# Moving the ones rows of the key buffers to another engine and retiming several stages of the static schedule (first-batch normalisation, row-max transpose, output reduction, tail)

A Trainium2 kernel in raw Bass, reviewed for correctness before it was run.

## The reference

~~~python
import numpy as np
import jax
import jax.numpy as jnp
def _softmax(x, axis=-1):
    return jax.nn.softmax(x, axis=axis)
def _gelu(x):
    return jax.nn.gelu(x, approximate=True)
def _silu(x):
    return jax.nn.silu(x)
def _sigmoid(x):
    return jax.nn.sigmoid(x)
def _layernorm(x, axis=-1, eps=1e-05):
    m = jnp.mean(x, axis=axis, keepdims=True)
    v = jnp.var(x, axis=axis, keepdims=True)
    return (x - m) / jnp.sqrt(v + eps)
def _scatter_add(tgt, idx, src, axis=0):
    return tgt.at[idx].add(src)
def _segment_sum(src, seg, n):
    return jax.ops.segment_sum(src, seg, n)
kernel_name = 'mk_sandwich_d1_jaxref_r4_8cb6d6'
def setup_inputs(seed: int=0):
    np.random.seed(seed)
    _w = jnp.asarray
    def _L0_attn_setup():
        import jax, jax.numpy as jnp
        import numpy as np
        B, S, H, NH, MRP = (4, 256, 256, 16, 64)
        DK = H // NH
        VOCAB = 2 * MRP + 1
        def _rel_idx(seq_len):
            r = jnp.arange(seq_len)
            dist = r[None, :] - r[:, None]
            return jnp.clip(dist, -MRP, MRP) + MRP
        key = jax.random.key(seed)
        ks = jax.random.split(key, 12)
        sc = 1.0 / np.sqrt(H)
        inp = {'x': jax.random.normal(ks[0], (B, S, H), jnp.float32), 'mask': jnp.ones((B, S), jnp.int32), 'Wq': jax.random.normal(ks[1], (H, H), jnp.float32) * sc, 'bq': jnp.zeros((H,), jnp.float32), 'Wk': jax.random.normal(ks[2], (H, H), jnp.float32) * sc, 'bk': jnp.zeros((H,), jnp.float32), 'Wv': jax.random.normal(ks[3], (H, H), jnp.float32) * sc, 'bv': jnp.zeros((H,), jnp.float32), 'Wo': jax.random.normal(ks[4], (H, H), jnp.float32) * sc, 'bo': jnp.zeros((H,), jnp.float32), 'embK': jax.random.normal(ks[5], (VOCAB, DK), jnp.float32), 'embV': jax.random.normal(ks[6], (VOCAB, DK), jnp.float32)}
        return inp
    _L0_attn_in = _L0_attn_setup()
    def _L0_ffn_setup():
        import jax, jax.numpy as jnp
        import numpy as np
        THRESH_FACTOR = 0.7
        def ternary_quantize(w):
            delta = THRESH_FACTOR * jnp.mean(jnp.abs(w))
            return jnp.where(w > delta, 1.0, jnp.where(w < -delta, -1.0, 0.0)).astype(w.dtype)
        key = jax.random.key(seed)
        k1, k2, k3 = jax.random.split(key, 3)
        B, S, D_IN, D_OUT = (8, 1024, 256, 256)
        inp = {'input': jax.random.normal(k1, (B, S, D_IN), dtype=jnp.float32), 'weight': jax.random.normal(k2, (D_OUT, D_IN), dtype=jnp.float32) * (1.0 / np.sqrt(D_IN)), 'alpha': jnp.ones((1,), dtype=jnp.float32), 'bias': jax.random.normal(k3, (D_OUT,), dtype=jnp.float32) * (1.0 / np.sqrt(D_IN))}
        return inp
    _L0_ffn_in = _L0_ffn_setup()
    _d = {'L0_attn_x': _L0_attn_in['x'], 'L0_attn_mask': _L0_attn_in['mask'], 'L0_attn_Wq': _L0_attn_in['Wq'], 'L0_attn_bq': _L0_attn_in['bq'], 'L0_attn_Wk': _L0_attn_in['Wk'], 'L0_attn_bk': _L0_attn_in['bk'], 'L0_attn_Wv': _L0_attn_in['Wv'], 'L0_attn_bv': _L0_attn_in['bv'], 'L0_attn_Wo': _L0_attn_in['Wo'], 'L0_attn_bo': _L0_attn_in['bo'], 'L0_attn_embK': _L0_attn_in['embK'], 'L0_attn_embV': _L0_attn_in['embV'], 'L0_ffn_weight': _L0_ffn_in['weight'], 'L0_ffn_alpha': _L0_ffn_in['alpha'], 'L0_ffn_bias': _L0_ffn_in['bias']}
    _x0 = _d['L0_attn_x']
    _d['L0_attn_x'] = jax.random.normal(jax.random.fold_in(jax.random.key(seed), 1), (8, 1024, 256), dtype=_x0.dtype)
    del _x0
    return _d
def reference(L0_attn_x, L0_attn_mask, L0_attn_Wq, L0_attn_bq, L0_attn_Wk, L0_attn_bk, L0_attn_Wv, L0_attn_bv, L0_attn_Wo, L0_attn_bo, L0_attn_embK, L0_attn_embV, L0_ffn_weight, L0_ffn_alpha, L0_ffn_bias):
    def _L0_attn_ref(x, mask, Wq, bq, Wk, bk, Wv, bv, Wo, bo, embK, embV):
        import jax, jax.numpy as jnp
        import numpy as np
        B, S, H, NH, MRP = (4, 256, 256, 16, 64)
        DK = H // NH
        VOCAB = 2 * MRP + 1
        def _rel_idx(seq_len):
            r = jnp.arange(seq_len)
            dist = r[None, :] - r[:, None]
            return jnp.clip(dist, -MRP, MRP) + MRP
        nb, seq_len, _ = x.shape
        idx = _rel_idx(seq_len)
        rk = embK[idx]
        rv = embV[idx]
        def proj(W, b):
            return (x @ W.T + b).reshape(nb, seq_len, NH, DK).transpose(0, 2, 1, 3)
        q = proj(Wq, bq)
        k = proj(Wk, bk)
        v = proj(Wv, bv)
        logits = jnp.einsum('bhqd,bhkd->bhqk', q, k) + jnp.einsum('bhqd,qkd->bhqk', q, rk)
        w = jax.nn.softmax(logits, axis=-1)
        out = jnp.einsum('bhqk,bhkd->bhqd', w, v) + jnp.einsum('bhqk,qkd->bhqd', w, rv)
        out = out.transpose(0, 2, 1, 3).reshape(nb, seq_len, NH * DK)
        return out @ Wo.T + bo
    def _L0_ffn_ref(input, weight, alpha, bias):
        import jax, jax.numpy as jnp
        import numpy as np
        THRESH_FACTOR = 0.7
        def ternary_quantize(w):
            delta = THRESH_FACTOR * jnp.mean(jnp.abs(w))
            return jnp.where(w > delta, 1.0, jnp.where(w < -delta, -1.0, 0.0)).astype(w.dtype)
        w_ternary = ternary_quantize(weight)
        w_eff = w_ternary * alpha
        out = jnp.einsum('bsd,od->bso', input, w_eff) + bias
        return out
    x = L0_attn_x
    x = x + _layernorm(_L0_attn_ref(_layernorm(x, axis=-1), L0_attn_mask, L0_attn_Wq, L0_attn_bq, L0_attn_Wk, L0_attn_bk, L0_attn_Wv, L0_attn_bv, L0_attn_Wo, L0_attn_bo, L0_attn_embK, L0_attn_embV), axis=-1)
    x = x + _layernorm(_L0_ffn_ref(_layernorm(x, axis=-1), L0_ffn_weight, L0_ffn_alpha, L0_ffn_bias), axis=-1)
    return x
_drawn_inputs = setup_inputs
def setup_inputs(seed=0):
    import zlib
    import numpy as np
    out = dict(_drawn_inputs(seed))
    spreads = {'L0_attn_bq': (0.0, 0.1),
     'L0_attn_bk': (0.0, 0.8),
     'L0_attn_bv': (0.0, 0.1),
     'L0_attn_bo': (0.0, 0.1)}
    factors = {'L0_ffn_bias': 8.0}
    for name, (base, spread) in spreads.items():
        noise = np.random.default_rng([zlib.crc32(name.encode()), seed]).standard_normal(out[name].shape)
        drawn = base * np.exp(spread * noise) if base else spread * noise
        out[name] = jnp.asarray(drawn.astype(out[name].dtype))
    for name, factor in factors.items():
        out[name] = (out[name] * factor).astype(out[name].dtype)
    return out
~~~

## The kernel before

This version passed the check below.

Parts that the change does not touch are left out, as marked.

~~~python
from contextlib import ExitStack
import numpy as np
import concourse.bass as bass
from concourse import mybir
F32 = mybir.dt.float32
BF16 = mybir.dt.bfloat16
I32 = mybir.dt.int32
ALU = mybir.AluOpType
ACT = mybir.ActivationFunctionType
AX = mybir.AxisListType
P = 128
B, S, H = 8, 1024, 256
NH, D, MRP = 16, 16, 64
VOCAB = 2 * MRP + 1
T = S // P
G = 2
HG = NH // G
STEPS = B * G * T
QPARTS = (0, 0, 0, 1, 1, 2)
KPARTS = (1, 0, 2, 0, 1, 0)
NB = len(QPARTS)
SPLIT = NB * D
FAR = SPLIT + 3
ROWS = FAR + 2
QDROWS = SPLIT + 6
CHUNK = 2
NCHUNK = T // CHUNK
CT = CHUNK * P
WIN = 2 * P
HALF = P // 2
FW, GW = P, HALF
PW = FW + GW
VW = D + 1
QG = 8
NQG = P // QG
NEAR = 3 * P
EXT = P + WIN - 1
EPS = 1e-5
LOWEST = -3.0e38
QRING, BRING, VRING = 4, 3, 3
class Sem:
    def __init__(self, handle):
        self.handle, self.value = handle, 0
    def up(self, n):
        self.value += n
        return (self, self.value)
class Queue:
    def __init__(self, done):
        self.items, self.done, self.seen = [], done, {}
    def wait(self, after):
        for sem, value in after:
            if self.seen.get(sem, 0) < value:
                self.seen[sem] = value
                self.items.append(lambda e, s=sem.handle, v=value: e.wait_ge(s, v))
    def do(self, f, after=(), signal=True):
        self.wait(after)
        if signal:
            tok = self.done.up(1)
            self.items.append(lambda e: f(e).then_inc(self.done.handle, 1))
            return tok
        self.items.append(f)
        return None
    def dma(self, out, in_, sem, after=()):
        self.wait(after)
        tok = sem.up(16)
        self.items.append(lambda e: e.dma_start(out, in_).then_inc(sem.handle, 16))
        return tok
    def run(self, engine):
        for f in self.items:
            f(engine)
def tile_layout(t):
    rest = [k for k in range(T) if abs(k - t) > 1]
    x = [k if 0 <= k < T else rest.pop(0) for k in (t - 1, t, t + 1)] + [rest.pop(0)]
    return x, rest
def score_pieces(t):
    first = max(P * t - HALF, 0)
    runs = []
    for c in range(0, S, HALF):
# ... lines 79 to 82 left out
        else:
            runs.append([c, k, HALF, side])
    return runs
def window(t):
    width = WIN if 0 < t < T - 1 else WIN - HALF
    return width, HALF if t == 0 else 0
def build(nc, a, out):
    ctx = ExitStack()
    with ctx:
        def sb(name, shape, dt=F32):
            return ctx.enter_context(nc.sbuf_tensor(name, shape, dt))
        def ps(name, cols):
            return ctx.enter_context(nc.psum_tensor(name, [P, cols], F32))
        def sem(name):
            return Sem(ctx.enter_context(nc.semaphore(name)))
# ... lines 98 to 109 left out
        farw = sb("farw", [P, 2, HG])
        partmask = sb("partmask", [SPLIT, 3])
        embk6 = sb("embk6", [SPLIT, VOCAB])
        bandtab = [sb(f"bandtab{i}", [SPLIT, PW], BF16) for i in range(2)]
        reltab = sb("reltab", [P, WIN, D])
        relbase = sb("relbase", [P, 2, D])
        small = sb("small", [P, 8])
        ks = [sb(f"ks{i}", [ROWS, HG, S], BF16) for i in range(2)]
        qs = [sb(f"qs{i}", [ROWS, 2, HG, P], BF16) for i in range(QRING)]
        ql, qr = ([q_[:, side] for q_ in qs] for side in range(2))
        vl = [sb(f"vl{i}", [P, T, HG, VW]) for i in range(VRING)]
# ... lines 121 to 148 left out
        qd = [nc.dram_tensor(f"qd{i}", [G, QDROWS, HG, S], BF16).ap() for i in range(2)]
        kd = [nc.dram_tensor(f"kd{i}", [G, SPLIT, HG, S], BF16).ap() for i in range(2)]
        BROW = HALF + PW + P
        bs = [nc.dram_tensor(f"bs{i}", [HG, P, BROW], F32) for i in range(2)]
        nmd = [nc.dram_tensor(f"nmd{i}", [2, HG, P], BF16) for i in range(2)]
        PE = Queue(sem("pe_done"))
        DVE = Queue(sem("dve_done"))
        ACTQ = Queue(sem("act_done"))
        POOL = Queue(sem("pool_done"))
        SP = Queue(sem("sp_done"))
# ... lines 159 to 165 left out
        s_bw, s_br = [sem(f"s_bw{i}") for i in range(2)], [sem(f"s_br{i}") for i in range(BRING)]
        s_xt, s_out = [sem(f"s_xt{i}") for i in range(2)], [sem(f"s_out{i}") for i in range(2)]
        cleared = POOL.do(lambda e: e.memset(band[0][:, 0:2, :], 0.0))
        xrow = a["x"].rearrange("(b c i p) h -> b c p i h", b=B, c=NCHUNK, i=CHUNK)
        x0_loaded = [SP.dma(attn[:, 0:CHUNK, :], xrow[0, 0], s_x0[0])]
        ident_loaded = SP.dma(ident[:], a["ident"], s_ident)
        for t_, n in ((wq, "WqT"), (wk, "WkT"), (wv, "WvT"), (bq, "bq"), (bk, "bk"),
                      (headmask, "headmask"), (kfar, "kfar")):
            src = a[n].rearrange("(i p) o -> p i o", p=P) if n.startswith("W") else a[n]
            SP.dma(t_[:], src, s_const)
        SP.dma(vb_raw, a["bv"].partition_broadcast(P), s_const)
        consts = SP.dma(vbase[:], a["efarV"].partition_broadcast(P), s_const)
        for c in range(1, NCHUNK):
            x0_loaded.append(SP.dma(attn[:, c * CHUNK:(c + 1) * CHUNK, :], xrow[0, c], s_x0[c]))
        for t_, n in ((wf, "WfT"), (wo, "WoT"), (relmask, "relmask"), (relsum, "relsum"), (partmask, "partmask"),
                      (embk6, "embk6")):
            src = a[n].rearrange("(i p) o -> p i o", p=P) if n.startswith("W") else a[n]
            tables = SP.dma(t_[:], src, s_table)
        for t_, n in ((bo, "bo"), (bf, "bf"), (alpha, "alpha"), (relbase, "relbase")):
            tables = SP.dma(t_[:], a[n].partition_broadcast(P), s_table)
        for i in range(2):
            zeroed = [SP.dma(bs[i].ap().rearrange("h p c -> p h c"),
                             band[0][:].rearrange("p h c -> p (h c)")[:, 0:BROW].rearrange("p (h c) -> p h c", h=1)
                             .broadcast_to([P, HG, BROW]), s_zero, [cleared])]
        ext = a["extV"]
        reltab_loaded = SP.dma(reltab[:].rearrange("p n d -> p (n d)"), bass.AP(ext.tensor, 0, [[D, P], [1, WIN * D]]), s_reltab)
        ones = ybuf[:, 0:P]
        ones_set = POOL.do(lambda e: e.memset(ones, 1.0))
        cleared = []
        oacc_zero = DVE.do(lambda e: e.memset(oacc[:], 0.0))
        vbase_ready = None
        for i in range(2):
            vbase_ready = POOL.do(lambda e, i=i: e.tensor_tensor(vbase[:, i, :], vbase[:, i, :], vb_raw, ALU.add),
                                  [consts])
        for i in range(2):
            farw_ready = DVE.do(lambda e, i=i: e.tensor_scalar(farw[:, i, :], headmask[:], kfar[:, i:i + 1], None,
                                                               ALU.mult), [consts])
        bank = {"n": 0, "held": None, "free": [oacc_zero, oacc_zero]}
        def small_bank():
            i = bank["n"] % 2
            if i == bank["held"]:
                i = 1 - i
            bank["n"] = i + 1
            return i, misc[i], bank["free"][i]
        def freed(i, tok):
            bank["free"][i] = tok
        tok = {}
        used = {"rowsT": [vbase_ready], "y": []}
        def set_k_ones(i):
            tok["k_ones", i] = DVE.do(lambda e: e.memset(ks[i][SPLIT:ROWS, :, :], 1.0))
        def set_v_ones():
            for t_ in vl + vr:
                tok["v_ones",] = POOL.do(lambda e, t_=t_: e.memset(t_[:, :, :, D:VW], 1.0))
        def make_tables():
            PE.wait([tables])
            for i, (n0, n1) in enumerate(((0, HALF + P), (HALF + P, WIN))):
                tok["reltab",] = POOL.do(lambda e, i=i, n0=n0, n1=n1: e.tensor_tensor(
                    reltab[:, n0:n1, :], reltab[:, n0:n1, :],
                    relbase[:, i:i + 1, :].broadcast_to([P, n1 - n0, D]), ALU.subtract), [tables, reltab_loaded])
            bt_f, bt_p, bt_h = x1[1], x1[0], relout[0:SPLIT, 0, 0:PW // 2].bitcast(BF16)
            jobs = [(0, 0, GW, 0, 0), (0, GW, FW, 0, VOCAB - 1), (1, 0, FW, 0, 0), (1, FW, GW, HALF, VOCAB - 1)]
            for tab, c, n, r, base in jobs:
                prev = DVE.do(lambda e, c=c, n=n, r=r, base=base: e.tensor_scalar(
                    bt_f[0:SPLIT, c:c + n], embk6[:, r:r + n], embk6[:, base:base + 1], None, ALU.subtract),
                    [tables, (DVE.done, DVE.done.value)])
                if c == 0:
                    continue
                for part in range(3):
                    prev = DVE.do(lambda e, tab=tab: e.tensor_copy(bt_h, bt_f[0:SPLIT, 0:PW]), [prev])
                    keep = bandtab[tab]
                    if part == 0:
                        prev = DVE.do(lambda e, k=keep: e.tensor_scalar(
                            bt_p[0:SPLIT, 0:PW], bt_h, partmask[:, 0:1], None, ALU.mult), [prev])
                    else:
                        prev = DVE.do(lambda e, i=part: e.scalar_tensor_tensor(
                            bt_p[0:SPLIT, 0:PW], bt_h, partmask[:, i:i + 1],
                            bt_p[0:SPLIT, 0:PW], ALU.mult, ALU.add), [prev])
                    prev = DVE.do(lambda e: e.tensor_tensor(bt_f[0:SPLIT, 0:PW], bt_f[0:SPLIT, 0:PW],
                                                            bt_h, ALU.subtract), [prev])
                tok["bandtab",] = DVE.do(lambda e, k=keep: e.tensor_copy(k[:, :], bt_p[0:SPLIT, 0:PW]), [prev])
        def make_ternary():
            prev = DVE.do(lambda e: e.tensor_reduce(small[:, 0:1], wf[:], AX.XY, ALU.add, apply_absolute_value=True), [tables])
            i_, m, free = small_bank()
            prev = PE.do(lambda e: e.matmul(m[:, 0:1], ones, small[:, 0:1], start=True, stop=True),
                         [prev, ones_set, free])
            used["y"] = [prev]
            prev = DVE.do(lambda e: e.tensor_scalar(small[:, 1:2], m[:, 0:1], 1.0 / (H * H), 0.7, ALU.mult, ALU.mult), [prev])
            freed(i_, prev)
            prev = DVE.do(lambda e: e.tensor_scalar(small[:, 2:3], small[:, 1:2], -1.0, None, ALU.mult), [prev])
            above, below = zbuf[0], zbuf[1]
            for i in range(2):
                DVE.do(lambda e, i=i: e.tensor_scalar(above[:], wf[:, i, :], small[:, 1:2], None, ALU.is_gt), [prev])
                prev = DVE.do(lambda e, i=i: e.tensor_scalar(below[:], wf[:, i, :], small[:, 2:3], None, ALU.is_lt), [prev])
                prev = DVE.do(lambda e, i=i: e.tensor_tensor(above[:], above[:], below[:], ALU.subtract), [prev])
                tok["wf",] = prev = DVE.do(lambda e, i=i: e.tensor_scalar(wf[:, i, :], above[:], alpha[:, 0:1], None, ALU.mult), [prev])
        ln_used = [[] for _ in range(4)]
        def inv_std(k, srcs, after):
            n = len(srcs)
            r = rs[k]
            for i, s_ in enumerate(srcs):
                prev = DVE.do(lambda e, s_=s_, i=i: e.bn_stats(stats[k][:, i, :], s_), after + ln_used[k])
            for i in range(n):
                prev = DVE.do(lambda e, i=i: e.bn_aggr(mv[k][:, i, :], stats[k][:, i, :]), [prev])
            prev = DVE.do(lambda e: e.tensor_scalar(r[:, 0, 0:n], mv[k][:, 0:n, 1], EPS, None, ALU.add), [prev])
            v, h_, y, w_ = (r[:, j, 0:n] for j in range(4))
            POOL.do(lambda e: e.tensor_scalar(h_, v, -0.5, None, ALU.mult), [prev])
            prev = POOL.do(lambda e: e.tensor_scalar(y.bitcast(I32), v.bitcast(I32), -0.5, float(0x5f3759df),
                                                     ALU.mult, ALU.add))
            for _ in range(3):
                prev = POOL.do(lambda e: e.tensor_tensor(w_, y, y, ALU.mult), [prev])
                prev = POOL.do(lambda e: e.tensor_tensor(w_, w_, h_, ALU.mult), [prev])
                prev = POOL.do(lambda e: e.tensor_scalar(w_, w_, 1.5, None, ALU.add), [prev])
                prev = POOL.do(lambda e: e.tensor_tensor(y, y, w_, ALU.mult), [prev])
            return prev
        def normed(q, k, i, dst, src, after):
            tok = q.do(lambda e: e.tensor_scalar(dst, src, mv[k][:, i, 0:1], rs[k][:, 2, i:i + 1],
                                                 ALU.subtract, ALU.mult), after)
            ln_used[k] = [tok]
            return tok
        st = {"xc": [], "xnT": [], "qf": [], "qparts": [], "kparts": [], "qres": []}
        q_loaded, k_loaded, v_written, v_read = {}, {}, {}, {}
        chunk_written = {}
        def prep(b, c):
            buf = b % 2
            loc = {}
            helper = DVE if b == 0 else POOL
            xs = xc[:] if b else attn[:, c * CHUNK:(c + 1) * CHUNK, :]
            lnset = 0 if b else c
            def load_x():
                loc["x"] = SP.dma(xc[:], xrow[b, c], s_x, st["xc"])
            def normalise():
                loc["rs"] = inv_std(lnset, [xs[:, i, :] for i in range(CHUNK)], [loc["x"] if b else x0_loaded[c]])
            def normalised():
                for i in range(CHUNK):
                    loc["xn"] = normed(helper, lnset, i, xs[:, i, :], xs[:, i, :], [loc["rs"]])
# ... lines 301 to 311 left out
            def project(w, bias, qp, used_):
# ... lines 313 to 328 left out
                loc["split"] = prev
                return ev
            def write(qp, used_, parts, dram, rows, name):
                s_ = s_chunk[name][buf][c]
# ... lines 333 to 346 left out
            def far_rows():
                i_, m, free = small_bank()
                mm = PE.do(lambda e, m=m: e.matmul(m[0:2 * HG, 0:G * CT], farw[:].rearrange("p a h -> p (a h)"),
                                                   qf[:].rearrange("p g t -> p (g t)"), start=True, stop=True),
                           [loc["q"], farw_ready, free])
                st["qf"] = st["qf"] + [mm]
                fv = qres[0:2 * HG, :, :]
                mv_ = m[0:2 * HG, 0:G * CT].rearrange("p (g t) -> p g t", g=G)
                cp = DVE.do(lambda e: e.tensor_copy(fparts[:, 0], mv_), [mm] + st["kparts"])
                ev = DVE.do(lambda e: e.tensor_tensor(fv, mv_, fparts[:, 0], ALU.subtract), [cp] + st["qres"])
                freed(i_, ev)
                cp = helper.do(lambda e: e.tensor_copy(fparts[:, 1], fv), [ev])
                loc["far"] = helper.do(lambda e: e.tensor_tensor(fparts[:, 2], fv, fparts[:, 1], ALU.subtract), [cp])
                st["qres"] = [loc["far"]]
            def write_far():
                for g in range(G):
                    w_ = SP.dma(bass.AP(qd[buf].tensor, (g * QDROWS + SPLIT) * HG * S + c * CT,
                                        [[S, 2 * HG], [2 * HG * S, 3], [1, CT]]), fparts[:, :, g, :],
                                s_chunk["far"][buf][c], [loc["far"]] + chunk_reads(b - 2))
                st["kparts"] = [w_]
                chunk_written[b, c].append(w_)
            def project_k():
                project(wk, bk, kparts, "kparts")
            def write_k():
                write(kparts, "kparts", KPARTS, kd, SPLIT, "kd")
            def project_v():
                i_, m, free = small_bank()
                for i in range(CHUNK):
                    for ih in range(2):
                        mm = PE.do(lambda e, i=i, ih=ih, m=m: e.matmul(
                            m[:, i * H:(i + 1) * H], xnT[:, ih, i * P:(i + 1) * P], wv[:, ih, :],
                            start=ih == 0, stop=ih == 1), [loc["xnT"], free], signal=ih == 1)
                for side, ring in enumerate((vl, vr)):
                    for g in range(G):
                        n = b * G + g
                        ev = DVE.do(lambda e, side=side, ring=ring, g=g, n=n, m=m: e.tensor_tensor(
                            ring[n % VRING][:, c * CHUNK:(c + 1) * CHUNK, :, 0:D].rearrange("p i h d -> p i h d"),
                            m[:, 0:CHUNK * H].rearrange("p (i g h d) -> p g i h d", i=CHUNK, g=G, h=HG)[:, g],
                            vbase[:, side:side + 1, g * P:(g + 1) * P].rearrange("p a (h d) -> p a h d", h=HG)
                            .broadcast_to([P, CHUNK, HG, D]), ALU.add),
                            [mm, vbase_ready] + v_read.get(n - VRING, []))
                        v_written[n] = [ev]
                freed(i_, ev)
            def xnT_free_after_v():
                project_v()
                xnT_free()
            def xnT_free():
                st["xnT"] = [(PE.done, PE.done.value)]
            if b == 0:
                return [(10 * c - 89.4, normalise), (10 * c - 80.5 if c else -89.3, normalised)] + [(c * 10 - 80 + i, f) for i, f in enumerate(
                    (transpose_x, project_q, far_rows, write_q, write_far, project_k, xnT_free_after_v, write_k))]
            return [(-7, load_x), (-5, normalise), (-5, normalised), (0, transpose_x), (1, project_q), (2, project_v),
                    (2.6, far_rows), (3.8, write_q), (5.6, project_k), (5.6, xnT_free), (4.6, write_far), (8.6, write_k)]
        def chunk_reads(b):
            if b < 0:
                return []
            return [q_loaded[s] for s in range(b * G * T, (b + 1) * G * T)][-QRING:] + \
                   [k_loaded[b * G + g, c] for g in range(G) for c in range(NCHUNK)]
        def get(*key):
            return [tok[key]] if key in tok else []
        def load_k(n, c):
            b, g = divmod(n, G)
            k_loaded[n, c] = SP.dma(ks[n % 2][0:SPLIT, :, c * CT:(c + 1) * CT], kd[b % 2][g, :, :, c * CT:(c + 1) * CT],
                                    s_ks[n % 2][c], chunk_written[b, c] + [tok["k_ones", n % 2]] + get("st_done", (n - 1) * T - 1))
        def load_q(s):
            n, t = divmod(s, T)
            b, g = divmod(n, G)
            i = s % QRING
            after = chunk_written[b, t // CHUNK] + get("st_done", s - QRING)
            src = qd[b % 2][g]
            for side in range(2):
                SP.dma(qs[i][0:SPLIT, side], src[0:SPLIT, :, t * P:(t + 1) * P], s_q[i], after)
                q_loaded[s] = SP.dma(qs[i][SPLIT:FAR, side],
                                     bass.AP(src.tensor, src.offset + (SPLIT + side) * HG * S + t * P,
                                             [[2 * HG * S, 3], [S, HG], [1, P]]), s_q[i], after)
        def band_raw(s, pair):
            i = s % QRING
            i_, m, free = small_bank()
            for j in range(2):
                h = 2 * pair + j
                for half in range(2):
                    mm = PE.do(lambda e, h=h, j=j, half=half, m=m: e.matmul(
                        m[HALF * half:HALF * (half + 1), j * PW:(j + 1) * PW],
                        ql[i][0:SPLIT, h, HALF * half:HALF * (half + 1)], bandtab[half][:], start=True, stop=True),
                        [q_loaded[s], tok["bandtab",], free], signal=j == 1)
            ev = ACTQ.do(lambda e, m=m: e.activation(praw[:, 2 * pair:2 * pair + 2, :].rearrange("p h c -> p (h c)"),
                                                     m[:, 0:2 * PW], ACT.Copy), [mm] + get("bw", s - 1))
            freed(i_, ev)
            tok["praw", s] = ev
        def band_write(s):
            k = s % 2
            for half, c0 in ((0, HALF), (1, P)):
                rows = slice(HALF * half, HALF * (half + 1))
                tok["bw", s] = SP.dma(bs[k].ap()[:, rows, c0:c0 + PW].rearrange("h p c -> p h c"), praw[rows, :, :],
                                      s_bw[k], [tok["praw", s]] + zeroed + get("br", s - 2))
        def band_read(s):
            k, i = s % 2, s % BRING
            after = [tok["bw", s]] + get("st_done", s - BRING)
            for half, c0, o, w in ((0, HALF, 0, HALF), (0, HALF + P, HALF, WIN - HALF),
# ... lines 446 to 450 left out
        def row_max(s, h):
            n, t = divmod(s, T)
            i, k, mx = s % QRING, ks[n % 2], maxes[s % 2]
            first = True
            kin = [k_loaded[n, c] for c in range(NCHUNK)] if t == 0 and h == 0 else []
# ... lines 456 to 479 left out
        def max_reduce(s):
            tok["negmax", s] = DVE.do(lambda e: e.tensor_reduce(negmax[s % 2][:], maxes[s % 2][:], AX.X, ALU.max, negate=True),
                                      [tok["max", s * HG + HG - 1, 1]] + get("nmT", s - 2))
        def max_rows(s):
            i_, m, free = small_bank()
            tr = PE.do(lambda e, m=m: e.matmul(m[0:HG, 0:P], negmax[s % 2][:], ident[:], start=True, stop=True,
# ... lines 486 to 489 left out
            freed(i_, tok["nm2", s])
        def max_write(s):
            tok["nmw", s] = SP.dma(nmd[s % 2].ap().rearrange("r h q -> h r q"), nm[:], s_nmw[s % 2], [tok["nm2", s]] + get("nm", s - 2))
        def max_read(s):
            tok["nm", s] = SP.dma(qs[s % QRING][FAR:ROWS].rearrange("r a h q -> r a (h q)"),
                                  bass.AP(nmd[s % 2], 0, [[HG * P, 2], [0, 2], [1, HG * P]]), s_nm[s % 2],
                                  [tok["nmw", s]] + get("st_done", s - QRING))
        bankT = {"n": 0}
        exp_tok = {}
        def weights(s, h, kind):
            n, t = divmod(s, T)
            i, k = s % QRING, ks[n % 2]
            tiles = tile_layout(t)[0 if kind == "X" else 1]
            j = bankT["n"] % 3
            bankT["n"] += 1
            m = logitsT[j]
            after = [tok["nm", s], q_loaded[s]] + get("exp", bankT["n"] - 4)
            for c, kt in enumerate(tiles):
                lhs = k[0:ROWS, h, kt * P:(kt + 1) * P]
                band_tile = kind == "X" and abs(kt - t) <= 1
                last = c == len(tiles) - 1
                if kt == t:
                    for half, q_ in ((0, qr[i]), (1, ql[i])):
                        mm = PE.do(lambda e, c=c, half=half, q_=q_, lhs=lhs: e.matmul(
                            m[:, c * P + HALF * half:c * P + HALF * (half + 1)], lhs,
                            q_[0:ROWS, h, HALF * half:HALF * (half + 1)], start=half == 0, stop=not band_tile,
                            skip_group_check=True), after, signal=False)
                else:
                    q_ = ql[i] if kt < t else qr[i]
                    mm = PE.do(lambda e, c=c, q_=q_, lhs=lhs: e.matmul(
                        m[:, c * P:(c + 1) * P], lhs, q_[0:ROWS, h, :], start=True, stop=not band_tile,
                        skip_group_check=True), after, signal=last and not band_tile)
                if band_tile:
# ... lines 523 to 544 left out
        def weighted(s, blk, kind):
            n, t = divmod(s, T)
            tiles = tile_layout(t)[0 if kind == "X" else 1]
            VL, VR = vl[n % VRING], vr[n % VRING]
# ... lines 549 to 553 left out
            for c, kt in enumerate(tiles):
                for j in range(4):
                    h = 4 * blk + j
                    V = VL if kt <= t else VR
# ... lines 558 to 569 left out
        RG = 512 // (2 * HG * QG)
        rel_bank = []
        def relative(pair, part, piece):
            t = 2 * pair % T
            if piece == 0:
                rel_bank[:] = small_bank()
                bank["held"] = rel_bank[0]
            i_, m, free = rel_bank
            after = [exp_tok[2 * pair + j, h, "X"] for j in range(2) for h in range(HG)] + [free, tok["reltab",]]
            for gq in range(piece * RG // 2, (piece + 1) * RG // 2):
                q0 = (part * RG + gq) * QG
# ... lines 581 to 591 left out
            if piece == 0:
                return
            bank["held"] = None
            tok["rel", pair] = mm
            if part == 2:
                relative_sum(pair, 0)
            ev = DVE.do(lambda e, m=m: e.tensor_tensor(
                relout[:, part % 2, :].rearrange("p (a c) -> p a c", c=QG), m[:].rearrange("p (a c) -> p a c", c=QG),
                relmask[:].rearrange("p (a c) -> p a c", a=1).broadcast_to([P, 512 // QG, QG]), ALU.mult),
                [mm] + get("relsum_last"))
            freed(i_, ev)
            tok["relout", pair, part] = ev
        def relative_sum(pair, half):
            src = relout[:].rearrange("p a (g j h c) -> p (a g) j h c", j=2, h=HG, c=QG)
            for st_ in range(2):
                for blk in range(2):
                    o0 = (st_ * 2 + blk) * P + half * HALF
                    for j in range(4):
                        mm = PE.do(lambda e, st_=st_, h=4 * blk + j, j=j, o0=o0: e.matmul(
                            oacc[32 * j:32 * j + D, o0:o0 + HALF], relsum[:], src[:, :, st_, h, :],
                            start=False, stop=True, skip_group_check=True),
                            [tok["relout", pair, 2 * half + 1]], signal=st_ == 1 and blk == 1 and j == 3)
            tok["relsum_last",] = mm
        def out_copy(pair):
            tok["o_out", pair] = ACTQ.do(lambda e: e.activation(oT[:].rearrange("p j a q -> p (j a q)"), oacc[:], ACT.Copy),
                                         [tok["pv_all", 2 * pair + 1], tok["relsum_last",]] + get("o_tr", 2 * pair - 1))
        def out_norm(s):
            n, t = divmod(s, T)
            b, g = divmod(n, G)
# ... lines 621 to 640 left out
        def transposed(src, after):
# ... lines 642 to 647 left out
            freed(i_, ev)
            return tr, ev
        def linear(w, bias, dst, after, dst_free):
            i_, m, free = small_bank()
# ... lines 652 to 656 left out
            used["rowsT"] = [mm]
            return ev
        def tail_attT(b, t):
            r = b * T + t
# ... lines 661 to 665 left out
        def tail_x1(b, t):
            r = b * T + t
            yn = normed(DVE, 1, 0, ybuf[:], ybuf[:], [tok["iy", r]])
            tok["x1", r] = POOL.do(lambda e: e.tensor_tensor(x1[r % 2][:], ybuf[:], x1[r % 2][:], ALU.add),
                                   [yn, tok["xt", r]])
            used["y"] = [tok["x1", r]]
        def tail_norm(b, t):
            r = b * T + t
            tok["ix", r] = inv_std(2, [x1[r % 2][:]], [tok["x1", r]])
        def tail_normed(b, t):
            r = b * T + t
            tok["xn1", r] = normed(DVE, 2, 0, zbuf[r % 2][:], x1[r % 2][:], [tok["ix", r]] + get("stored", r - 2))
        def tail_x1T(b, t):
            r = b * T + t
            _, tok["x1T", r] = transposed(zbuf[r % 2], [tok["xn1", r]])
        def tail_ff(b, t):
            r = b * T + t
            z = zbuf[r % 2]
            ev = linear(wf, bf, z, [tok["x1T", r], tok["wf",]], get("stored", r - 2))
            tok["iz", r] = inv_std(3, [z[:]], [ev])
        def tail_out(b, t):
            r = b * T + t
            z = zbuf[r % 2]
            zn = normed(DVE, 3, 0, z[:], z[:], [tok["iz", r]])
            tok["z", r] = POOL.do(lambda e: e.tensor_tensor(z[:], z[:], x1[r % 2][:], ALU.add), [zn])
        def tail_store(b, t):
            r = b * T + t
            last_tile[r % 2] = tok["stored", r] = SP.dma(otile[r], zbuf[r % 2][:], s_out[r % 2], [tok["z", r]])
        todo = {}
        def at(slot, f, *args):
            todo.setdefault(slot, []).append((f, args))
        set_k_ones(0)
        at(-30, set_k_ones, 1)
        at(-71, set_v_ones)
        at(-42.5, make_tables)
        at(-12, make_ternary)
        for b in range(B):
            for c in range(NCHUNK):
                first = ((b - 1) * G * T + T + c) * HG + 12 if b else 0
                for x, stage in prep(b, c):
                    at(first + x, stage)
        for s in range(STEPS):
            n, t = divmod(s, T)
            b, g = divmod(n, G)
            pair, odd = divmod(s, 2)
            z = pair * 2 * HG
            w0 = z + 5.6 * odd
            m0 = z - 13.8 + 7.8 * odd
            if t == 0:
                for c in range(NCHUNK):
                    at(z - 41.8 + (8 * c if n else 0), load_k, n, c)
            at(m0 - 10.5 if s >= QRING else -42, load_q, s)
            for heads in range(HG // 2):
                at(m0 - 8 + 0.7 * heads, band_raw, s, heads)
            at(m0 - 5.3, band_write, s)
            at(m0 - 3.9, band_read, s)
            for h in range(HG):
                at(m0 + 0.97 * h, row_max, s, h)
            at(m0 + 7.3, max_reduce, s)
            at(m0 + 8.15, max_rows, s)
            at(m0 + 8.2, max_write, s)
            at(m0 + 9.1, max_read, s)
            for blk in range(2):
                o = w0 + 2.8 * blk
                for j in range(4):
                    at(o + 0.35 * j, weights, s, 4 * blk + j, "X")
                    at(o + 1.4 + 0.35 * j, weights, s, 4 * blk + j, "Y")
                at(o + 1.96, weighted, s, blk, "X")
                at(o + 3.36, weighted, s, blk, "Y")
            if odd:
                for part in range(4):
                    at(z + 11.2 + 1.1 * part, relative, pair, part, 0)
                    at(z + 11.75 + 1.1 * part, relative, pair, part, 1)
                at(z + 16.2, relative_sum, pair, 1)
                at(z + 16.3, out_copy, pair)
                at(z + 17.1, out_norm, s - 1)
                at(z + 17.4, out_norm, s)
            if g == 1:
                o = s * HG + T * HG + 3 if b < B - 1 else z + 18 + 3 * odd
                for x, f in ((-3, tail_load), (0, tail_attT), (0.8, tail_wo), (3, tail_x1), (4, tail_norm),
                             (6.2, tail_normed), (7.2, tail_x1T), (8, tail_ff), (10.2, tail_out), (11.4, tail_store)):
                    at(o + x, f, b, t)
        for slot in sorted(todo):
            for f, args in todo[slot]:
                f(*args)
        SP.wait([last_tile[0], last_tile[1]])
        with nc.Block() as block:
            @block.sync
            def _(e):
                SP.run(e)
            @block.gpsimd
            def _(e):
                POOL.run(e)
            @block.tensor
            def _(e):
                PE.run(e)
            @block.vector
            def _(e):
                DVE.run(e)
            @block.scalar
            def _(e):
                ACTQ.run(e)
def kernel(L0_attn_x, L0_attn_mask, L0_attn_Wq, L0_attn_bq, L0_attn_Wk, L0_attn_bk, L0_attn_Wv, L0_attn_bv, L0_attn_Wo,
           L0_attn_bo, L0_attn_embK, L0_attn_embV, L0_ffn_weight, L0_ffn_alpha, L0_ffn_bias):
    from concourse import bacc
    from concourse.bass_utils import run_bass_kernel_spmd
    def arr(v):
        return np.asarray(v)
    order = np.arange(H).reshape(G, HG, D).transpose(0, 2, 1).reshape(-1)
    embK, embV = arr(L0_attn_embK), arr(L0_attn_embV)
    near = np.clip(np.arange(EXT) - EXT // 2, -MRP, MRP) + MRP
    p = np.arange(P)
    f32 = np.float32
    ins = {
        "x": arr(L0_attn_x).reshape(B * S, H),
        "WqT": arr(L0_attn_Wq).T[:, order], "WkT": arr(L0_attn_Wk).T[:, order],
        "WvT": arr(L0_attn_Wv).T, "WoT": arr(L0_attn_Wo).T, "WfT": arr(L0_ffn_weight).T,
        "bq": arr(L0_attn_bq)[order].reshape(G, P).T, "bk": arr(L0_attn_bk)[order].reshape(G, P).T,
        "bv": arr(L0_attn_bv), "bo": arr(L0_attn_bo), "bf": arr(L0_ffn_bias), "alpha": arr(L0_ffn_alpha),
        "efarV": np.stack([np.tile(embV[0], NH), np.tile(embV[-1], NH)]),
        "relbase": np.stack([embV[0], embV[-1]]),
        "extV": embV[near].reshape(-1),
        "kfar": np.stack([np.repeat(embK[0], HG), np.repeat(embK[-1], HG)], axis=1),
        "embk6": np.tile(embK.T, (NB, 1)),
        "ident": np.eye(P, dtype=f32),
        "headmask": (p[:, None] % HG == np.arange(HG)).astype(f32),
        "relmask": (QG - 1 - p[:, None] // D == np.arange(QG)).astype(f32),
        "relsum": (p[:, None] % D == np.arange(D)).astype(f32),
        "partmask": (np.repeat(KPARTS, D)[:, None] == np.arange(3)).astype(f32),
    }
    nc = bacc.Bacc("TRN2", target_bir_lowering=False, num_devices=1)
    aps = {}
    for k in ins:
        ins[k] = np.ascontiguousarray(ins[k])
        aps[k] = nc.dram_tensor("in_" + k, ins[k].shape, mybir.dt.from_np(ins[k].dtype), kind="ExternalInput").ap()
    out = nc.dram_tensor("out", (B * S, H), F32, kind="ExternalOutput").ap()
    build(nc, aps, out)
    r = run_bass_kernel_spmd(nc, [{"in_" + k: v for k, v in ins.items()}], core_ids=[0])
    return r.results[0]["out"].reshape(B, S, H)
~~~

## The change

The author wants a tighter static schedule. The constant rows 96 to 100 of each `ks` buffer are now filled by the Pool engine, which frees the Vector engine during start-up, with waits on Pool's own counter around the fill. Chunks 1 to 3 of the first batch are normalised earlier. The row-max transpose, the last relative reduction with its copy and normalisation, and three tail stages move by a fraction of a slot so that each engine finds its inputs ready.

~~~diff
--- before.py
+++ after.py
@@ -211,9 +211,10 @@
             bank["free"][i] = tok
         tok = {}
         used = {"rowsT": [vbase_ready], "y": []}
         def set_k_ones(i):
-            tok["k_ones", i] = DVE.do(lambda e: e.memset(ks[i][SPLIT:ROWS, :, :], 1.0))
+            tok["k_ones", i] = POOL.do(lambda e: e.memset(ks[i][SPLIT:ROWS, :, :], 1.0), [(POOL.done, POOL.done.value)])
+            POOL.wait([tok["k_ones", i]])
         def set_v_ones():
             for t_ in vl + vr:
                 tok["v_ones",] = POOL.do(lambda e, t_=t_: e.memset(t_[:, :, :, D:VW], 1.0))
         def make_tables():
@@ -392,9 +393,9 @@
                 xnT_free()
             def xnT_free():
                 st["xnT"] = [(PE.done, PE.done.value)]
             if b == 0:
-                return [(10 * c - 89.4, normalise), (10 * c - 80.5 if c else -89.3, normalised)] + [(c * 10 - 80 + i, f) for i, f in enumerate(
+                return [(10 * c - 89.4, normalise), (10 * c - 85.5 if c else -89.3, normalised)] + [(c * 10 - 80 + i, f) for i, f in enumerate(
                     (transpose_x, project_q, far_rows, write_q, write_far, project_k, xnT_free_after_v, write_k))]
             return [(-7, load_x), (-5, normalise), (-5, normalised), (0, transpose_x), (1, project_q), (2, project_v),
                     (2.6, far_rows), (3.8, write_q), (5.6, project_k), (5.6, xnT_free), (4.6, write_far), (8.6, write_k)]
         def chunk_reads(b):
@@ -721,10 +722,10 @@
             at(m0 - 3.9, band_read, s)
             for h in range(HG):
                 at(m0 + 0.97 * h, row_max, s, h)
             at(m0 + 7.3, max_reduce, s)
-            at(m0 + 8.15, max_rows, s)
-            at(m0 + 8.2, max_write, s)
+            at(m0 + 8.3, max_rows, s)
+            at(m0 + 8.35, max_write, s)
             at(m0 + 9.1, max_read, s)
             for blk in range(2):
                 o = w0 + 2.8 * blk
                 for j in range(4):
@@ -735,16 +736,16 @@
             if odd:
                 for part in range(4):
                     at(z + 11.2 + 1.1 * part, relative, pair, part, 0)
                     at(z + 11.75 + 1.1 * part, relative, pair, part, 1)
-                at(z + 16.2, relative_sum, pair, 1)
-                at(z + 16.3, out_copy, pair)
-                at(z + 17.1, out_norm, s - 1)
-                at(z + 17.4, out_norm, s)
+                at(z + 16.45, relative_sum, pair, 1)
+                at(z + 16.5, out_copy, pair)
+                at(z + 17.3, out_norm, s - 1)
+                at(z + 17.6, out_norm, s)
             if g == 1:
                 o = s * HG + T * HG + 3 if b < B - 1 else z + 18 + 3 * odd
                 for x, f in ((-3, tail_load), (0, tail_attT), (0.8, tail_wo), (3, tail_x1), (4, tail_norm),
-                             (6.2, tail_normed), (7.2, tail_x1T), (8, tail_ff), (10.2, tail_out), (11.4, tail_store)):
+                             (6.2, tail_normed), (7.3, tail_x1T), (8, tail_ff), (10.4, tail_out), (11.6, tail_store)):
                     at(o + x, f, b, t)
         for slot in sorted(todo):
             for f, args in todo[slot]:
                 f(*args)
~~~

## The check

The check is the build for the chip, then a run in the instruction-level simulator with its race detector on. The run must end, and the outputs must be finite and agree with the reference within bounds. The ways it can end:

A. it passes
B. a data race: two accesses to the same memory (SBUF, PSUM or DRAM) that nothing orders, a PSUM bank conflict among them
C. a semaphore race: a wait that different increments can meet, or an increment or clear that is not ordered with a wait and can change what the wait sees
D. deadlock or hang: instructions wait on each other for ever, whether the build finds the cycle, the simulator stops, or the run times out
E. NaN or inf turns up in an output or on the way
F. wrong values: finite, but they differ from the reference by more than the check allows
G. a read of memory that was never written or still holds another tile's data, or an access out of bounds
H. the build refuses the kernel: no space, an operand or instruction that the hardware rules do not allow, or a check of the builder such as low-precision accumulation
I. the chip stops the program with an error

## The review, before the run

**Deadlock.** Every wait uses a token returned by an instruction already emitted, because `Sem.up` counts at emission. A token missing at emission raises a KeyError through `tok[...]` or is silently dropped by `get`. The wait graph therefore follows emission order and cannot close a cycle. The real risk of retiming is a `get`, or shared state such as `ln_used`, `used` and `bank["held"]`, evaluated on the wrong side of a moved stage.

**`ks` ones rows.** Before `set_k_ones(0)` Pool has signalled four times: band memset, ones memset and two vbase adds. It waits for 4, fills, and waits for 5. These waits concern only Pool's own earlier work. `load_k` still carries `tok["k_ones", n % 2]`, so SP waits before issuing the DMA, and PE waits on `k_loaded` at `t == 0 and h == 0`. The DMA writes rows 0:96 and the memset rows 96:101, which are disjoint. The token for buffer 1 is emitted at -30 and first needed at 64 - 41.8 = 22.2. Start partition 96 with five partitions is legal, and bf16 in SBUF is fine for Pool. The Trainium skill's GPSIMD Engine Reference says consecutive Pool instructions are no barrier between cores; the waits cover that too. `vb_raw` appears to live in `rowsT` (`used = {"rowsT": [vbase_ready], ...}`), so no overlap with `ks` is visible.

**First-batch normalisation.** `normalise` for chunk c is at 10c-89.4, `normalised` now at 10c-85.5 for chunks 1 to 3 (chunk 0 stays at -89.3), and `transpose_x` at 10c-80. So `loc["rs"]` exists before use and `loc["xn"]` before the transpose. Each chunk has its own statistics set (`lnset = c`) and its own slice of `attn`. Neither `normalise` nor `normalised` takes a small bank.

**Row max.** Reduce is at m0+7.3, rows at 8.3, write at 8.35 and read at 9.1, so the order holds. For odd steps, row_max of the next step (m0+8.2) now precedes max_rows. It uses the other `maxes` parity, and max_rows reads `negmax[s % 2]`. In the pair frame max_rows falls at 10.5 and 2.3. The held-bank windows start at 11.2, so it enters none.

**oacc and oT.** Let z' = z+16. `relative_sum` is at z'+0.45, `out_copy` at z'+0.5, and `out_norm` at z'+1.3 and z'+1.6. The next pair's first `weighted` is at z'+1.96, so the copy token exists before oacc is rewritten. `out_copy` takes `tok["relsum_last",]` just after it is set. The next pair's `relout` overwrite reads `relsum_last` near z'+11.75. The next `out_copy` finds `o_tr` set at z'+1.6. The two exps now ahead of `out_copy` on ACT need only earlier matmuls.

**Tail, batches 0 to 6.** Tiles are 8 slots apart.
- `rowsT` is written at o+7.3 and consumed at o+8. The next tile's `tail_attT` shares slot o+8 but is appended after `tail_ff`.
- `tail_out` at o+10.4 precedes the reload of the same `x1` buffer at o+13.
- The store at o+11.6 precedes the next `tail_normed` on that `zbuf` at o+22.2.

**Tail, last batch.** Tiles start at z+18 and z+21.
- Set 3 is the tight one. The even `tail_out` is at z+28.4 and the odd `tail_ff` at z+29, so `ln_used[3]` is updated in time.
- `rowsT` intervals are 18 to 18.8, 21 to 21.8, 25.3 to 26 and 28.3 to 29, all disjoint.
- `out_norm` at 17.3 and 17.6 precedes `tail_attT` at 18 and 21.
- `x1` reloads at z+31 and z+34 follow `tail_out` at 28.4 and 31.4.

**Semaphores.** `pool_done` is incremented only by Pool, in order, and totals adjust automatically. No DMA semaphore changes.

**Numerics.** Same operations, values and accumulation order into oacc.

**Least trusted.** The out_copy/out_norm move, because the bodies of `weighted` and `out_norm` are partly omitted. Their relative emission order to each other is unchanged.

A 94%, B 3%, C 0.5%, D 0.5%, E 0.3%, F 0.5%, G 0.5%, H 0.6%, I 0.1%.

Forecast: A.

## The result

The version passed the check.

## An earlier try

An earlier version of this change failed with a data race:

~~~text
RaceCondition: Single-core race (core 0)
WRITE(rowsT) without proper synchronization with prior op READ(rowsT) which is PE instruction #4958, but this WRITE is only synchronized with PE instructions through #4943.
Prior Instruction I-16293 :  PE Matmult wait:S[act_done]>=615 out=[dt.float32@misc0_set:[[512, 128], [1, 256]]] in=[dt.float32@wf_set:[[512, 128], [1, 256]], dt.float32@rowsT_set:[[256, 128], [1, 128]]] start_tensor_calc=True stop_tensor_calc=False tile_size=(128, 128) tile_position=(0, 0) 
Current Instruction I-60812 : ACT Activation wait:S[pe_done]>=1076 out=[dt.float32@rowsT_set:[[256, 128], [1, 256]]] in=[dt.float32@misc1_set:[[512, 128], [1, 256]], 0, 1, 0] func=ActivationFunctionType.Copy  update:S[act_done]++1
~~~

From that version to this one:

~~~diff
--- before.py
+++ after.py
@@ -738,19 +738,19 @@
                     at(z + 11.2 + 1.1 * part, relative, pair, part, 0)
                     at(z + 11.75 + 1.1 * part, relative, pair, part, 1)
                 at(z + 16.45, relative_sum, pair, 1)
                 at(z + 16.5, out_copy, pair)
                 at(z + 17.3, out_norm, s - 1)
                 at(z + 17.6, out_norm, s)
             if g == 1:
                 o = s * HG + T * HG + 3 if b < B - 1 else z + 18 + 3 * odd
                 for x, f in ((-3, tail_load), (0, tail_attT), (0.8, tail_wo), (3, tail_x1), (4, tail_norm),
-                             (6.2, tail_normed), (7.4, tail_x1T), (8.3, tail_ff), (10.5, tail_out), (11.7, tail_store)):
+                             (6.2, tail_normed), (7.3, tail_x1T), (8, tail_ff), (10.4, tail_out), (11.6, tail_store)):
                     at(o + x, f, b, t)
         for slot in sorted(todo):
             for f, args in todo[slot]:
                 f(*args)
         SP.wait([last_tile[0], last_tile[1]])
         with nc.Block() as block:
             @block.sync
             def _(e):
                 SP.run(e)
~~~

## Which parts matter

Each of these was run through the same check:

- the change without its part at lines 215 to 215 (from `tok["k_ones", i] = DVE.do(lambda e: e.memset(ks[i][SPLIT:ROWS, :, :], `) of the kernel before: passed the check
- the change without its part at lines 396 to 396 (from `return [(10 * c - 89.4, normalise), (10 * c - 80.5 if c else -89.3, no`) of the kernel before: passed the check
- the change without its part at lines 725 to 726 (from `at(m0 + 8.15, max_rows, s)`) of the kernel before: passed the check

## Why

**The place with no margin is `rowsT`.** `linear` records its last matmul with `used["rowsT"] = [mm]`. The record says when the buffer may be rewritten, so it works only if the consuming `linear` is emitted before the next `transposed` that fills `rowsT`. For batches 0 to 6, `o = s * HG + T * HG + 3`, so tiles lie 8 slots apart.

In this version `tail_x1T` fills `rowsT` at o+7.3 and `tail_ff` reads it at o+8. The next tile's `tail_attT` has offset 0 and also lands at o+8. Both keys are the same integer, and `todo.setdefault(slot, []).append((f, args))` keeps append order. Step s appends its `tail_ff` before step s+1 appends its `tail_attT`, so the read is emitted first and its token is recorded.

**The earlier try shows the slip.** It had `(7.4, tail_x1T), (8.3, tail_ff)`. There the next `tail_attT` at o+8 is emitted before this tile's `tail_ff`. Its write of `rowsT` can then know only an older reader. The tool reports a Matmult that reads `wf` and `rowsT`, "PE instruction #4958", while the ACT write of `rowsT` is "only synchronized with PE instructions through #4943".

In the last batch tiles start at z+18 and z+21, and the same offsets would stay disjoint (25.4 to 26.3 and 28.4 to 29.3). By this count the fault belongs to batches 0 to 6. The repair also moved `tail_x1T`, `tail_out` and `tail_store`; no run separates these. By the count, `tail_ff` returning to 8 decides it.

**Ones rows of `ks`.** Four Pool instructions are signalled before `set_k_ones(0)`. It waits for 4, fills, and waits for 5. `load_k` carries `[tok["k_ones", n % 2]]`, and `row_max` gathers `k_loaded` in `kin`, whose use is in omitted lines; if PE waits on it there, PE is ordered behind the fill. Dropping that token from `load_k` would leave the first readers of rows 96 to 100 of `ks[1]` without a visible order (not run). For `ks[0]` the first batch's `inv_std` puts later Pool work, on which `normalised` waits, behind the fill. The version that keeps the Vector fill also passed, so the move is not needed for correctness.

**First-batch normalisation.** The order is `normalise` at 10c-89.4, `normalised` at 10c-85.5 (chunk 0 at -89.3) and `transpose_x` at 10c-80. `lnset = 0 if b else c` gives each chunk its own statistics. The version with -80.5 kept passed too.

**Row max.** The order is reduce 7.3, rows 8.3, write 8.35, read 9.1. For odd steps the next `row_max` (m0+8.2) now precedes `max_rows`, but it uses the other `maxes` buffer. `weights` indexes `tok["nm", s]` directly, so a read placed after it would fail while the schedule is built (not run). The version with the old slots passed.

**Output reduction.** `relative_sum` at z+16.45 sets `tok["relsum_last",]` before `out_copy` at z+16.5 takes it. The next pair's first `weighted` is at z+17.96. In the last batch `out_norm` at 17.3 and 17.6 precedes `tail_attT` at 18 and 21. Moving `out_copy`, and `out_norm` behind it, past z+17.96 would emit the copy after the next pair's `weighted`, whose writes, presumably to `oacc`, are in omitted lines (not run).

**Not settled.** No run leaves out the output-reduction or tail moves alone. The bodies of `weighted`, `out_norm`, `transposed` and `linear` are partly omitted, so their waits are confirmed only by the pass as a whole.

## On a chip

The simulator pass does not show that the new slots are faster on a chip. The Trainium skill's page "SBUF — State Buffer" says that GpSimd shares an SBUF port pair with the Vector engine under an exclusive lock, so the moved fill may block, or be blocked by, Vector work in a two-port mode. Nothing shown is a chip run.

## The review in hindsight

The forecast was right. The deciding step was the tail line: "`rowsT` is written at o+7.3 and consumed at o+8. The next tile's `tail_attT` shares slot o+8 but is appended after `tail_ff`." That is the exact boundary the earlier try crossed with `tail_ff` at 8.3. The review's opening, which named emission-time state such as `used` as the real risk of retiming, also pointed there.

The ranking is open to argument. It gave least trust to the `out_copy` and `out_norm` move, because bodies there are omitted, although `out_copy` lies over a slot before the next `weighted`. The `rowsT` reuse has no gap at all: two stages share a slot and only the append order separates them. That zero margin was in the review's own numbers and could have been named beside it, though the kernel before also has `tail_ff` at 8, with the same tie, and passed.

## What to carry to other kernels

When stages of a hand-placed schedule move, list each single-copy scratch buffer and check that every consumer is emitted before the next producer, across neighbouring tiles. A reuse wait taken from a "last reader" record protects only readers already emitted when the producer looks it up. Where two stages share a slot, check the tie-break: here 8 passes, and the earlier try with 8.3 was a data race. Count each spacing of the loop separately, because offsets that are disjoint at one spacing can overlap at another.
